# A change to a kernel

A Trainium2 kernel in raw Bass. Each change is traced through the code before it is run; then its result is given, and at the end why.

## The inputs

From the reference program:

~~~python
kernel_name = 'mk_xattn_ffn_d1_seqx_r2_861f9f'
~~~

The reference program's inputs, by name, type and shape:

~~~text
x: float32 [2, 2048, 512]
ctx_1024: float32 [2, 77, 512]
L0_xattn_Wq: float32 [512, 512]
L0_xattn_bq: float32 [512]
L0_xattn_Wk: float32 [512, 512]
L0_xattn_bk: float32 [512]
L0_xattn_Wv: float32 [512, 512]
L0_xattn_bv: float32 [512]
L0_xattn_Wo: float32 [512, 512]
L0_xattn_bo: float32 [512]
L0_ffn_w_gate: float32 [1408, 512]
L0_ffn_w_up: float32 [1408, 512]
L0_ffn_w_down: float32 [512, 1408]
~~~

## The kernel

This version passes the check below. Parts that the changes do not touch are left out, as marked.

~~~python
from contextlib import ExitStack
import numpy as np
import concourse.bass as bass
from concourse import mybir
F32 = mybir.dt.float32
F32R = mybir.dt.float32r
BF16 = mybir.dt.bfloat16
I16 = mybir.dt.int16
ACT = mybir.ActivationFunctionType
ALU = mybir.AluOpType
AX = mybir.AxisListType
P = 128
B, SEQ, E = 2, 2048, 512
CTX = 77
HEADS, HD = 16, 32
FF = 1408
EC = E // P
FC = FF // P
T = B * SEQ // P
# ... lines 20 to 24 left out
S_HEADS = 6
S_PARTS = [(0, 0, 4), (1, 4, 6), (1, 6, 8), (2, 8, 12), (3, 12, 16)]
HALF_HEADS = HEADS // 2
HALF_ROWS = HALF_HEADS * CTX
PV_CHUNKS = -(-HALF_ROWS // P)
VW = HD + 1
def pv_chunk(k):
    lo, hi = k * P, min((k + 1) * P, HALF_ROWS)
    return hi - lo, lo // CTX, (hi - 1) // CTX
PLACED = sum(pv_chunk(k)[2] - pv_chunk(k)[1] + 1 for k in range(PV_CHUNKS))
# ... lines 35 to 44 left out
GU_N = 352
GU = FF // GU_N
HQ_GROUPS = [(0, 4), (4, 8), (8, FC)]
# ... lines 48 to 50 left out
def reached(value):
    return not isinstance(value, int) or value > 0
def bcast(ap, n):
    return ap.unsqueeze(2).to_broadcast([ap.shape[0], ap.shape[1], n])
# ... lines 55 to 57 left out
    def __init__(self, lo=None, hi=None):
        self.cols = slice(lo, hi)
        self.blocks = slice(lo and lo // BLK, hi and hi // BLK)
ALL = Part()
class Quant:
    def __init__(self, ctx, nc, name, n):
        nb = n // BLK
        sb = lambda s, shape, dt=F32: ctx.enter_context(nc.sbuf_tensor(f"{name}_{s}", shape, dt))
        sem = lambda s: ctx.enter_context(nc.semaphore(f"{name}_{s}"))
# ... lines 67 to 73 left out
    def block_max(self, v, src, part=ALL):
        v.tensor_reduce(self.amax[:, part.blocks], blocks(src[:, part.cols]), AX.X, ALU.max,
                        apply_absolute_value=True).then_inc(self.amax_ready, 1)
    def block_scale(self, v, done, factor=1.0 / QMAX, part=ALL):
# ... lines 78 to 80 left out
    def invert(self, v, done, part=ALL):
        v.wait_ge(self.scale_ready, done)
        v.reciprocal(self.inv[:, part.blocks], self.scale[:, part.blocks]).then_inc(self.inv_ready, 1)
    def negate(self, v, done, factor=1.0, part=ALL):
# ... lines 85 to 87 left out
    def divide(self, v, done, src, part=ALL):
# ... lines 89 to 91 left out
    def shift(self, s, done, part=ALL):
        s.wait_ge(self.z_ready, done)
        s.activation(self.magic[:, part.cols], self.z[:, part.cols], ACT.Copy, scale=ULP_SHIFT).then_inc(self.shifted_ready, 1)
    def make_magic(self, v, done, part=ALL):
# ... lines 96 to 98 left out
    def add_magic(self, v, done, part=ALL):
# ... lines 100 to 102 left out
    def take_magic(self, v, done, part=ALL):
# ... lines 104 to 106 left out
    def rescale(self, v, done, out, part=ALL):
# ... lines 108 to 110 left out
def split_matmuls(pe, out, pairs, rhs_slice=None):
    n = len(pairs)
    last = None
    for i, (lh, ll, rh, rl) in enumerate(pairs):
        pe.matmul(out, lh, rh, start=(i == 0), stop=False)
        pe.matmul(out, lh, rl, start=False, stop=False)
        last = pe.matmul(out, ll, rh, start=False, stop=(i == n - 1))
# ... lines 118 to 121 left out
class Setup:
    def __init__(self, nc):
        with ExitStack() as sctx:
            def row(*tiles):
                sctx.enter_context(nc.sbuf_tensor(f"kept_{tiles[0][0]}", [P, KEPT], F32))
                made = [sctx.enter_context(nc.sbuf_tensor(name, shape, F32)) for name, shape in tiles]
                used = sum(int(np.prod(shape[1:])) for _, shape in tiles)
                sctx.enter_context(nc.sbuf_tensor(f"left_{tiles[0][0]}", [P, ROOM - used], F32))
                return made
# ... lines 131 to 138 stand in the diff
        self.setup = Setup(nc)
        self.wguh, self.wgul = sb("wguh", [P, EC, 2 * FF], F32R), sb("wgul", [P, EC, 2 * FF], F32R)
        self.ident = sb("ident", [P, P])
        self.half_neg, self.eps = sb("half_neg", [P, 1]), sb("eps", [P, 1])
        self.minus_one, self.over_qmax = sb("minus_one", [P, 1]), sb("over_qmax", [P, 1])
        self.xin = sb("xin", [P, RING, E])
# ... lines 145 to 148 left out
        self.xn_ps = ctx.enter_context(nc.psum_tensor("xn_ps", [P, 512], F32))
        self.x1_stored, self.wd_stored = ctx.enter_context(nc.semaphore("x1_stored")), ctx.enter_context(nc.semaphore("wd_stored"))
GU_PIECES = 2 * FC
PIECES = GU_PIECES + FC
class FfnInput:
    def __init__(self, ctx, nc, k):
        sb = lambda name, shape: ctx.enter_context(nc.sbuf_tensor(name, shape, F32))
        sem = lambda name: ctx.enter_context(nc.semaphore(name))
# ... lines 157 to 165 left out
    def x1(self, t):
        return self.k.xin[:, (t + T) % RING, :]
# ... lines 168 to 171 left out
    def norm_stats(self, dve, t):
        dve.wait_ge(self.x1_loaded, 16 * (t + 1))
        dve.bn_stats(self.stats[:], self.x1(t)).then_inc(self.stats_ready, 1)
        dve.wait_ge(self.stats_ready, 1)
        dve.wait_ge(self.stats_ready, t + 1)
        dve.bn_aggr(self.mv[:], self.stats[:]).then_inc(self.mv_ready, 1)
# ... lines 178 to 193 left out
    def block_max(self, dve, t):
        dve.wait_ge(self.xc_ready, t + 1)
        self.quant.block_max(dve, self.k.xn[:])
# ... lines 197 to 207 left out
    def transpose(self, pe, t):
        pe.wait_ge(self.xq_ready, t + 1)
        if reached(t):
            pe.wait_ge(self.xql_ready, t)
        for c in range(EC):
            last = pe.transpose(self.k.xn_ps[:, c * P:(c + 1) * P], self.k.w_q[:, c * P:(c + 1) * P], self.k.ident[:])
        last.then_inc(self.xqT_done, 1)
    def high(self, act, t):
        act.wait_ge(self.xqT_done, t + 1)
        act.activation(self.k.xnh[:].rearrange("p c k -> p (c k)"), self.k.xn_ps[:], ACT.Copy).then_inc(self.xqh_ready, 1)
    def low(self, dve, t):
        dve.wait_ge(self.xqh_ready, t + 1)
        dve.tensor_tensor(self.k.xnl[:].rearrange("p c k -> p (c k)"), self.k.xn_ps[:],
                          self.k.xnh[:].rearrange("p c k -> p (c k)").bitcast(F32), ALU.subtract).then_inc(self.xql_ready, 1)
def attention(nc, k, f, x, ctx_in, Wq, bq, Wk, bk, Wv, bv, Wo, bo, w_gate, w_up, w_down, x1_dram, wd_dram):
    with ExitStack() as ctx:
        sb = lambda name, shape, dt=F32: ctx.enter_context(nc.sbuf_tensor(name, shape, dt))
        ps = lambda name, shape: ctx.enter_context(nc.psum_tensor(name, shape, F32))
        sem = lambda name: ctx.enter_context(nc.semaphore(name))
        TP = 3
        ident = k.ident
        ident16 = sb("ident16", [P, P], BF16)
        mask = sb("mask", [P, CTX], BF16)
# ... lines 231 to 236 stand in the diff
        xin, xn, xnh, xnl, w_q, wquant, xn_ps = k.xin, k.xn, k.xnh, k.xnl, k.w_q, k.quant, k.xn_ps
        w_in = sb("w_in", [P, 2, E])
        x_loaded, piece_loaded, v_placed = sem("x_loaded"), sem("piece_loaded"), sem("v_placed")
        stats = sb("stats", [P, 6])
        mv = sb("mv", [P, 2])
# ... lines 242 to 248 stand in the diff
            kp = sps("kp", [P, 2, 512])
            sps("under_s", [P, 512])
            tp = sps("tp", [P, TP, E])
        q = sb("q", [P, E])
# ... lines 253 to 258 left out
        x1 = sb("x1", [P, 2, E])
        woh, wol = sb("woh", [P, EC, E], F32R), sb("wol", [P, EC, E], F32R)
        att = sb("att", [P, E])
        ath, atl = sb("ath", [P, EC, P], F32R), sb("atl", [P, EC, P], F32R)
        wd_out = sb("wd_out", [P, 2, 2, E], F32R)
        q_ps = ps("q_ps", [P, 512])
# ... lines 265 to 277 stand in the diff
        xb_ready = sem("xb_ready")
        xnT_done, xnh_ready, xnl_ready = sem("xnT_done"), sem("xnh_ready"), sem("xnl_ready")
        q_done, q_copied, qT_done, q_ready = sem("q_done"), sem("q_copied"), sem("qT_done"), sem("q_ready")
        s_done, smax_ready, nsmax_ready, probs_ready = (sem(n) for n in ("s_done", "smax_ready", "nsmax_ready", "probs_ready"))
        pT_done, pT_ready = sem("pT_done"), sem("pT_ready")
        pv_done, rsum_ready, att_ready = sem("pv_done"), sem("rsum_ready"), sem("att_ready")
        atT_done, ath_ready, atl_ready = sem("atT_done"), sem("ath_ready"), sem("atl_ready")
        wo_done, x1_ready, x1_stored = sem("wo_done"), sem("x1_ready"), k.x1_stored
        wq_ready, wT_done = sem("wq_ready"), sem("wT_done")
# ... lines 287 to 289 left out
        LAST = T + 1
# ... lines 291 to 305 left out
        def _(sp):
# ... lines 307 to 315 left out
            def load_piece(n):
# ... lines 317 to 320 left out
                if n < GU_PIECES:
                    src = (w_gate, w_up)[n // FC].rearrange("(f p) d -> f p d", p=P)[n % FC]
                    dst = w_in[:, n % 2, :]
                else:
                    c = n - GU_PIECES
                    src = w_down.rearrange("(r p) f -> p r f", p=P)[:, :, c * P:(c + 1) * P]
                    dst = w_in[:, n % 2, :].rearrange("p (r f) -> p r f", f=P)
                sp.dma_start(dst, src).then_inc(piece_loaded, 16)
            def store_piece(n):
# ... lines 330 to 332 left out
                if c >= 1:
                    sp.wait_ge(wd_stored, 16 * c)
# ... lines 335 to 350 stand in the diff
            for t in range(2, RING):
# ... lines 352 to 366 stand in the diff
                store(t)
                if t + RING < T:
                    load(t + RING)
                else:
                    f.load(sp, t + RING - T, x1_t[t + RING - T])
# ... lines 372 to 374 left out
        def _(pool):
            def row_scale(t):
                pool.wait_ge(mv_ready, t + 1)
                if reached(t):
                    pool.wait_ge(rstd_ready, t)
                pool.tensor_tensor(veps[:], mv[:, 1:2], k.eps[:], ALU.add).then_inc(veps_ready, 1)
                pool.wait_ge(veps_ready, t + 1)
                pool.tensor_tensor(rstd[:], veps[:], k.half_neg[:], ALU.pow).then_inc(rstd_ready, 1)
# ... lines 383 to 385 left out
            def divide_piece(n):
                wquant.divide(pool, n + 1, w_in[:, n % 2, :])
            def rescale_piece(n):
                if reached(n):
                    pool.wait_ge(wT_done, n)
                wquant.rescale(pool, n + 1, w_q[:]).then_inc(wq_ready, 1)
# ... lines 392 to 398 left out
            pool.memset(ident[:], 0.0).then_inc(ident_zero, 1)
            pool.memset(mask[:], 0.0).then_inc(ident_zero, 1)
            pool.wait_ge(ident_zero, 2)
            pool.affine_select(out=ident[:], in_=ident[:], compare_op=ALU.not_equal, fill=1.0, base=0,
                               pattern=[[-1, P]], channel_multiplier=1).then_inc(ident_ready, 1)
            pool.affine_select(out=mask[:], in_=mask[:], compare_op=ALU.is_ge, fill=MASKED, base=0,
                               pattern=[[-1, CTX]], channel_multiplier=1).then_inc(const_ready, 1)
            pool.memset(k.half_neg[:], -0.5).then_inc(const_ready, 1)
            pool.memset(k.eps[:], LN_EPS).then_inc(pool_consts, 1)
# ... lines 408 to 430 stand in the diff
                f.scalars(pool, t)
        @block.tensor
        def _(pe):
# ... lines 434 to 442 stand in the diff
                            pe.wait_ge(wtl_ready, lows_of(n - TP + 1))
                    if i == 3 and n % TP < 2:
                        pe.wait_ge(v_ready, n % TP + 1)
                    for c in range(EC):
# ... lines 447 to 474 stand in the diff
                if reached(a):
                    pe.wait_ge(q_ready, a)
# ... lines 477 to 481 left out
            def transpose_q(a):
                pe.wait_ge(q_copied, a + 1)
                for c in range(EC):
                    last = pe.transpose(q_ps[:, c * P:(c + 1) * P], q[:, c * P:(c + 1) * P], ident[:])
                last.then_inc(qT_done, 1)
            def transpose_piece(n):
                pe.wait_ge(wq_ready, n + 1)
                if isinstance(n, int):
                    pe.wait_ge(xnl_ready, (1, 2, 2)[n] if n < 3 else min(n, T))
                    if n == 2:
                        pe.wait_ge(wl_ready, 2)
                else:
                    pe.wait_ge(xnl_ready, n)
                for c in range(4):
                    last = pe.transpose(xn_ps[:, c * P:(c + 1) * P], w_q[:, c * P:(c + 1) * P], ident[:])
                last.then_inc(wT_done, 1)
            def transpose_att(t):
# ... lines 499 to 501 left out
                for c in range(EC):
                    last = pe.transpose(w_ps[:, c * P:(c + 1) * P], att[:, c * P:(c + 1) * P], ident[:])
                last.then_inc(atT_done, 1)
            def transpose_probs(t):
                pe.wait_ge(probs_ready, S_BANKS * (t + 1))
                for i in range(2 * PV_CHUNKS):
                    half, c = divmod(i, PV_CHUNKS)
                    rows = pv_chunk(c)[0]
# ... lines 510 to 513 left out
            def transpose_xn(t):
# ... lines 515 to 519 left out
                for c in range(EC):
                    last = pe.transpose(xn_ps[:, c * P:(c + 1) * P], xn[:, c * P:(c + 1) * P], ident[:])
# ... lines 522 to 527 left out
            def scores(a):
# ... lines 529 to 535 left out
                for i, (c, h0, h1) in enumerate(S_PARTS):
# ... lines 537 to 541 left out
                    last = pe.matmul(out, qt[:, c, :], kbd[:, b, c, (h0 % 4) * CTX:(h0 % 4 + h1 - h0) * CTX],
                                     start=not causal, stop=True)
                    if i in (1, 3, 4):
                        last.then_inc(s_done, 1)
            def probs_v(t):
                pe.wait_ge(pT_ready, S_BANKS * (t + 1))
                if reached(t):
                    pe.wait_ge(att_ready, 2 * t)
                b = t // TB
                if not reached(t):
# ... lines 552 to 557 stand in the diff
                        i = half * PV_CHUNKS + c
                        last = pe.matmul(o_ps[:, half, h0 * VW:(h1 + 1) * VW], probsT[0:rows, i, :],
                                         vbd[0:rows, b, half, c, 0:(h1 - h0 + 1) * VW],
                                         start=(c == 0), stop=(c == PV_CHUNKS - 1), skip_group_check=True)
                    last.then_inc(pv_done, 1)
# ... lines 563 to 568 stand in the diff
                    transpose_probs(a - 1)
                if valid(a):
# ... lines 571 to 587 left out
            weight_transposed(1)
            transpose_xn(0)
# ... lines 590 to 604 stand in the diff
            def att_high(t):
                act.wait_ge(atT_done, t + 1)
                if reached(t):
                    act.wait_ge(wo_done, t)
                act.activation(ath[:].rearrange("p c k -> p (c k)"), w_ps[:], ACT.Copy).then_inc(ath_ready, 1)
# ... lines 610 to 614 left out
            def piece_high(n, down):
                act.wait_ge(wT_done, n + 1)
                if down:
                    c = n - GU_PIECES
                    if isinstance(c, int) and c >= 2:
                        act.wait_ge(wd_stored, 16 * (c - 1))
                    if not isinstance(c, int):
                        act.wait_ge(wd_stored, 16 * (c - 1))
                    dst = wd_out[:, c % 2, 0, :].rearrange("p (c k) -> p c k", k=P)
                else:
                    dst = k.wguh[:, :, bass.ds(n * P, P)]
                act.activation(dst, xn_ps[:].rearrange("p (c k) -> p c k", k=P), ACT.Copy).then_inc(wh_ready, 1)
# ... lines 627 to 639 left out
            def exps(t):
                if reached(t):
                    act.wait_ge(pT_done, S_BANKS * t)
                for bank in range(S_BANKS):
                    act.wait_ge(nsmax_ready, S_BANKS * t + bank + 1)
                    heads = range(bank * S_HEADS, min((bank + 1) * S_HEADS, HEADS))
                    for h in heads:
                        o = (h % S_HEADS) * CTX
                        last = act.activation(probs[:, h * CTX:(h + 1) * CTX], s_ps[:, bank, o:o + CTX], ACT.Exp,
                                              bias=nsmax[:, h:h + 1], scale=SCALE)
                    last.then_inc(probs_ready, 1)
            def iteration(a, n, down=None):
                down = n >= GU_PIECES if isinstance(n, int) else down
# ... lines 653 to 671 left out
                if piece(n):
                    piece_high(n, down)
                if first_input(a, 0):
                    act.wait_ge(q_done, T)
                    f.high(act, 0)
            def weight_high(i):
# ... lines 678 to 712 stand in the diff
        @block.vector
        def _(dve):
            def att_low(t):
# ... lines 716 to 718 left out
                dve.tensor_tensor(atl[:].rearrange("p c k -> p (c k)"), w_ps[:],
                                  ath[:].rearrange("p c k -> p (c k)").bitcast(F32), ALU.subtract).then_inc(atl_ready, 1)
            def q_bias(t):
                dve.wait_ge(qT_done, t + 1)
                if reached(t):
                    dve.wait_ge(s_done, S_BANKS * t)
                dve.tensor_tensor(qt[:], q_ps[:].rearrange("p (c k) -> p c k", k=P), bcast(bqc[:], P), ALU.add).then_inc(q_ready, 1)
# ... lines 726 to 735 left out
            def score_max(t):
                if reached(t):
                    dve.wait_ge(probs_ready, S_BANKS * t)
                for bank in range(S_BANKS):
                    h0, h1 = bank * S_HEADS, min((bank + 1) * S_HEADS, HEADS)
                    dve.wait_ge(s_done, S_BANKS * t + bank + 1)
                    dve.tensor_reduce(smax[:, h0:h1],
                                      s_ps[:, bank, 0:(h1 - h0) * CTX].rearrange("p (h s) -> p h s", s=CTX),
                                      AX.X, ALU.max).then_inc(smax_ready, 1)
                    dve.wait_ge(smax_ready, S_BANKS * t + bank + 1)
                    dve.tensor_scalar(nsmax[:, h0:h1], smax[:, h0:h1], -SCALE, None, ALU.mult).then_inc(nsmax_ready, 1)
# ... lines 747 to 757 left out
            def norm_stats(t):
                dve.wait_ge(x_loaded, 16 * (t + 1))
                dve.bn_stats(stats[:], xin[:, t % RING, :]).then_inc(stats_ready, 1)
                dve.wait_ge(stats_ready, 1)
                dve.wait_ge(stats_ready, t + 1)
                dve.bn_aggr(mv[:], stats[:]).then_inc(mv_ready, 1)
            def norm_apply(t):
                dve.wait_ge(rstd_ready, t + 1)
                if reached(t):
                    dve.wait_ge(xnT_done, t)
                dve.tensor_scalar(xn[:], xin[:, t % RING, :], mv[:, 0:1], rstd[:, 0:1],
                                  ALU.subtract, ALU.mult).then_inc(xn_ready, 1)
            def piece_low(n, down):
                dve.wait_ge(wh_ready, n + 1)
                if down:
                    c = n - GU_PIECES
                    high, low = (wd_out[:, c % 2, i, :].rearrange("p (c k) -> p c k", k=P) for i in range(2))
                else:
                    high, low = (w[:, :, bass.ds(n * P, P)] for w in (k.wguh, k.wgul))
                dve.tensor_tensor(low, xn_ps[:].rearrange("p (c k) -> p c k", k=P), high.bitcast(F32),
                                  ALU.subtract).then_inc(wl_ready, 1)
            def iteration(a, n, down=None):
# ... lines 780 to 826 left out
                if piece(n):
                    piece_low(n, down)
                if first_input(a, 0):
                    f.low(dve, 0)
            def biases():
                dve.wait_ge(small_done, 1)
# ... lines 833 to 838 stand in the diff
                    dve.wait_ge(wth_ready, n + 1)
                    dve.tensor_tensor(lo[:, n % EC, :], tp[:, n % TP, :], hi[:, n % EC, :].bitcast(F32),
                                      ALU.subtract).then_inc(wtl_ready, 1)
            def piece_scales(n):
                dve.wait_ge(piece_loaded, 16 * (n + 1))
                wquant.block_max(dve, w_in[:, n % 2, :])
                if reached(n):
                    dve.wait_ge(wq_ready, n)
                wquant.block_scale(dve, n + 1)
                wquant.invert(dve, n + 1)
                wquant.negate(dve, n + 1)
            def piece_rounded(n):
                wquant.make_magic(dve, n + 1)
                wquant.add_magic(dve, n + 1)
                wquant.take_magic(dve, n + 1)
            dve.wait_ge(ident_ready, 1)
# ... lines 855 to 878 stand in the diff
def feed_forward(nc, k, f, x1_dram, wd_dram, st_dram, out):
    with ExitStack() as ctx:
        sb = lambda name, shape, dt=F32: ctx.enter_context(nc.sbuf_tensor(name, shape, dt))
        sem = lambda name: ctx.enter_context(nc.semaphore(name))
        ident = k.ident
        wd = sb("wd", [P, 2, FC, E], F32R)
        silu = sb("silu", [P, 2, GU_N])
        hid = sb("hid", [P, FF])
        hqf = sb("hqf", [P, FC, P])
        hqh, hql = sb("hqh", [P, FC, P], F32R), sb("hql", [P, FC, P], F32R)
        y = sb("y", [P, 2, E])
        hquant = Quant(ctx, nc, "hquant", FF)
# ... lines 891 to 895 left out
        ps = lambda name, shape: ctx.enter_context(nc.psum_tensor(name, shape, F32))
        g_ps = ps("g_ps", [P, 2, 512])
        u_ps = ps("u_ps", [P, 2, 512])
        hq_ps = ps("hq_ps", [P, 2, 4, P])
        d_ps = ps("d_ps", [P, E])
        wd_loaded = sem("wd_loaded")
        xqh, xql, xquant = k.xnh, k.xnl, k.quant
        gate_done, up_done, silu_ready, hid_ready = (sem(n) for n in ("gate_done", "up_done", "silu_ready", "hid_ready"))
        cols_ready, rows_done, rows_ready = sem("cols_ready"), sem("rows_done"), sem("rows_ready")
        rows_stored, wide_loaded, hgt_loaded = sem("rows_stored"), sem("wide_loaded"), sem("hgt_loaded")
        hqf_ready, hqh_ready, hql_ready = sem("hqf_ready"), sem("hqh_ready"), sem("hql_ready")
        last_ready, lastT_done, lasth_ready, lastl_ready = (sem(n) for n in (
            "last_ready", "lastT_done", "lasth_ready", "lastl_ready"))
        down_done, y_ready, y_stored = sem("down_done"), sem("y_ready"), sem("y_stored")
        x1_t = x1_dram.rearrange("(t p) d -> t p d", p=P)
        out_t = out.rearrange("b (t p) d -> (b t) p d", p=P)
        NG = len(HQ_GROUPS)
        END = T - 1
        lasth, lastl = (w[:, 0, 0:FF].rearrange("p (c k) -> p c k", k=P) for w in (k.wguh, k.wgul))
        FIRST_PART, LAST_PART = Part(None, 2 * GU_N), Part(2 * GU_N, None)
        def looped(t):
# ... lines 917 to 930 stand in the diff
        def _(sp):
            def store(t):
                sp.wait_ge(y_ready, t + 1)
# ... lines 934 to 970 left out
        def _(pe):
# ... lines 972 to 988 left out
            def scales_transposed(t):
# ... lines 990 to 992 left out
                pe.transpose(hq_ps[0:FB, 0, 0, :], scale_cols[:], ident[:]).then_inc(rows_done, 1)
            def last_transposed(g):
                pe.wait_ge(last_ready, 1 if g == 0 else 2)
                if g < 2:
                    pe.wait_ge(rows_ready, END)
                else:
                    pe.wait_ge(lastl_ready, g - 1)
                c0, c1 = HQ_GROUPS[g]
# ... lines 1001 to 1024 stand in the diff
                    up(a, 0)
                if looped(a - 1):
# ... lines 1027 to 1031 left out
                    up(a, 2)
                    gate(a, 3)
                if valid(a + 1):
# ... lines 1035 to 1048 stand in the diff
                act.wait_ge(gate_done, GU * t + c + 1)
                if reached(GU * t + c - 1):
                    act.wait_ge(hid_ready, GU * t + c - 1)
                act.activation(silu[:, c % 2, :], g_ps[:, c % 2, 0:GU_N], ACT.Silu).then_inc(silu_ready, 1)
            def turn_scales(t):
                act.wait_ge(hquant.scale_ready, t + 1)
                if reached(t):
                    act.wait_ge(rows_done, t)
                act.activation(scale_cols[:].rearrange("p (b c) -> p b c", c=FC),
                               hquant.scale[:].rearrange("p (c b) -> p b c", c=FC), ACT.Copy).then_inc(cols_ready, 1)
            def scale_rows_out(t):
                act.wait_ge(rows_done, t + 1)
                if reached(t):
                    act.wait_ge(rows_stored, 16 * t)
# ... lines 1063 to 1071 stand in the diff
                act.activation(lasth[:, c0:c1, :], hq_ps[:, g % 2, 0:c1 - c0, :], ACT.Copy).then_inc(lasth_ready, 1)
            def iteration(a):
                if valid(a + 1) and reached(a):
                    f.centre(act, a + 1)
# ... lines 1076 to 1083 stand in the diff
                    hq_high(a - 2)
                if valid(a):
                    silu_of_gate(a, 0)
# ... lines 1087 to 1091 left out
                if is_end(a):
                    hquant.shift(act, T, FIRST_PART)
                if valid(a):
                    silu_of_gate(a, 3)
# ... lines 1096 to 1105 stand in the diff
                dve.wait_ge(silu_ready, GU * t + c + 1)
                dve.wait_ge(up_done, GU * t + c + 1)
                dve.tensor_tensor(hid[:, c * GU_N:(c + 1) * GU_N], u_ps[:, c % 2, 0:GU_N], silu[:, c % 2, :],
                                  ALU.mult).then_inc(hid_ready, 1)
            def grid(t):
                dve.wait_ge(hquant.sum_ready, t + 1)
                if reached(t):
                    dve.wait_ge(hgt_loaded, 16 * t)
                dve.scalar_tensor_tensor(out=hg[:], in0=hquant.magic[:], scalar=ULP_FLOOR, in1=hquant.z[:],
                                         op0=ALU.max, op1=ALU.subtract).then_inc(hquant.grid_ready, 1)
            def hq_full(t):
                dve.wait_ge(hgt_loaded, 16 * (t + 1))
                dve.wait_ge(wide_loaded, 16 * (P // BLK) * (t + 1))
# ... lines 1119 to 1132 stand in the diff
                hquant.divide(dve, done, hid[:], part)
            def round_last(part, done):
                hquant.make_magic(dve, done, part)
                hquant.add_magic(dve, done, part)
                hquant.take_magic(dve, done, part)
                hquant.rescale(dve, done, hquant.z[:], part).then_inc(last_ready, 1)
            def add_residual(t):
# ... lines 1140 to 1146 stand in the diff
                if h:
                    hquant.block_max(dve, hid[:])
                if x:
                    f.norm_stats(dve, a + 1)
                if h:
                    if reached(a - 1):
                        dve.wait_ge(cols_ready, a - 1)
                    hquant.block_scale(dve, done)
# ... lines 1155 to 1162 stand in the diff
                    add_residual(a - 3)
                if x:
                    f.block_max(dve, a + 1)
# ... lines 1166 to 1183 left out
                if looped(a - 2):
                    hq_low(a - 2)
                if valid(a):
                    gate_times_up(a, 2)
# ... lines 1188 to 1206 stand in the diff
    st_dram = nc.dram_tensor("st_dram", (P // BLK, FC * P), F32, kind="Internal").ap()
    with ExitStack() as ctx:
        k = Shared(ctx, nc)
        f = FfnInput(ctx, nc, k)
        attention(nc, k, f, x, ctx_in, Wq, bq, Wk, bk, Wv, bv, Wo, bo, w_gate, w_up, w_down, x1_dram, wd_dram)
# ... lines 1212 to 1228 left out
~~~

## The check

Each version is built for the chip and then run in the instruction-level simulator with its race detector on. The run must end, and the outputs must be finite and agree with the reference within bounds. A version can fail by a data race, a semaphore race, a deadlock, NaN or inf, wrong values, a read of memory that it has not written, or a refusal by the build. The simulator fills memory that was never written with NaN and refuses most reads of bytes that still belong to an earlier tile.

## Change 1, to the kernel above

~~~diff
--- before.py
+++ after.py
@@ -131,8 +131,7 @@
             self.w_nat = [row((f"w_nat{i}", [P, EC, E]))[0] for i in range(4)]
             self.wkt, self.wvt = row(("wkt", [P, EC, E]))[0], row(("wvt", [P, EC, E]))[0]
             self.cin, self.ctxT = row(("cin", [CTX, B, E]), ("ctxT", [P, EC, B, CTX]))
-            self.bk_row, self.bv_row, self.bias_nat, self.ones = row(
-                ("bk_row", [1, E]), ("bv_row", [1, E]), ("bias_nat", [EC, P]), ("ones", [1, B * CTX]))
+            self.bv_all, self.bias_nat = row(("bv_all", [CTX, E]), ("bias_nat", [EC, 2, P]))
 class Shared:
     def __init__(self, ctx, nc):
         sb = lambda name, shape, dt=F32: ctx.enter_context(nc.sbuf_tensor(name, shape, dt))
@@ -231,6 +230,7 @@
         vext = sb("vext", [CTX, B, 2, HALF_HEADS, VW])
         wqh, wql = sb("wqh", [P, EC, E], F32R), sb("wql", [P, EC, E], F32R)
         bqc = sb("bqc", [P, EC])
+        bkc = sb("bkc", [P, EC])
         bo_all = sb("bo_all", [P, E])
         kbd = sb("kbd", [P, B, EC, 4 * CTX])
         vbd = sb("vbd", [P, B, 2, PV_CHUNKS, PV_HEADS * VW])
@@ -242,7 +242,7 @@
         veps = sb("veps", [P, 1])
         rstd = sb("rstd", [P, 1])
         w_nat, wkt, wvt, cin, ctxT = k.setup.w_nat, k.setup.wkt, k.setup.wvt, k.setup.cin, k.setup.ctxT
-        bk_row, bv_row, bias_nat, ones = k.setup.bk_row, k.setup.bv_row, k.setup.bias_nat, k.setup.ones
+        bv_all, bias_nat = k.setup.bv_all, k.setup.bias_nat
         with ExitStack() as sctx:
             sps = lambda name, shape, dt=F32: sctx.enter_context(nc.psum_tensor(name, shape, dt))
             sps("under_q", [P, 512])
@@ -265,13 +265,13 @@
         s_ps = ps("s_ps", [P, S_BANKS, 512])
         o_ps = ps("o_ps", [P, 2, 512])
         w_ps = ps("w_ps", [P, 512])
-        w_loaded, in_loaded, bias_loaded = [sem(f"w_loaded{i}") for i in range(4)], sem("in_loaded"), sem("bias_loaded")
+        w_loaded, in_loaded = [sem(f"w_loaded{i}") for i in range(5)], sem("in_loaded")
         ident_zero, ident_ready, const_ready = sem("ident_zero"), sem("ident_ready"), sem("const_ready")
         wt_done, wth_ready, wtl_ready = sem("wt_done"), sem("wth_ready"), sem("wtl_ready")
         small_done, small_ready = sem("small_done"), sem("small_ready")
         k_done, kbd_ready = sem("k_done"), sem("kbd_ready")
         v_done, v_ready = sem("v_done"), sem("v_ready")
-        rows_loaded = sem("rows_loaded")
+        rows_loaded, bv_loaded = sem("rows_loaded"), sem("bv_loaded")
         zeroed, pool_consts = sem("zeroed"), sem("pool_consts")
         stats_ready, mv_ready, veps_ready, rstd_ready, xn_ready = (sem(n) for n in (
             "stats_ready", "mv_ready", "veps_ready", "rstd_ready", "xn_ready"))
@@ -335,16 +335,18 @@
                 sp.dma_start(wd_dram[:, :, c, :], wd_out[:, c % 2].bitcast(F32)).then_inc(wd_stored, 16)
             def load_weight(i, w):
                 sp.dma_start(w_nat[i][:], w.rearrange("(c p) d -> p c d", p=P)).then_inc(w_loaded[i], 16)
-            load_weight(0, Wk)
+            for d, loaded in ((0, w_loaded[0]), (E // 2, w_loaded[4])):
+                sp.dma_start(w_nat[0][:, :, d:d + E // 2],
+                             Wk.rearrange("(c p) d -> p c d", p=P)[:, :, d:d + E // 2]).then_inc(loaded, 16)
             sp.dma_start(cin[:], ctx_in.rearrange("b s d -> s b d")).then_inc(in_loaded, 16)
-            sp.dma_start(bias_nat[:], bq.rearrange("(c p) -> c p", p=P)).then_inc(in_loaded, 16)
-            for dst, row in ((bk_row, bk), (bv_row, bv)):
-                sp.dma_start(dst[:], row.rearrange("(a n) -> a n", a=1)).then_inc(bias_loaded, 16)
+            for i, row in enumerate((bq, bk)):
+                sp.dma_start(bias_nat[:, i, :], row.rearrange("(c p) -> c p", p=P)).then_inc(in_loaded, 16)
             load(0)
             load_weight(1, Wq)
             load_piece(0)
             load(1)
             load_weight(2, Wv)
+            sp.dma_start(bv_all[:], bv.rearrange("(a n) -> a n", a=1).to_broadcast(bv_all.shape)).then_inc(bv_loaded, 16)
             sp.dma_start(bo_all[:], bo.rearrange("(a n) -> a n", a=1).to_broadcast(bo_all.shape)).then_inc(rows_loaded, 16)
             load_piece(1)
             load_weight(3, Wo)
@@ -352,15 +354,16 @@
                 load(t)
             load_piece(2)
             load_piece(3)
-            sp.wait_ge(v_ready, B)
             sp.wait_ge(const_ready, 3)
             sp.wait_ge(zeroed, 2)
-            for c in range(PV_CHUNKS):
-                rows, h0, h1 = pv_chunk(c)
-                for h in range(h0, h1 + 1):
-                    lo, hi = max(h * CTX, c * P), min((h + 1) * CTX, c * P + rows)
-                    sp.dma_start(vbd[lo - c * P:hi - c * P, :, :, c, (h - h0) * VW:(h - h0 + 1) * VW],
-                                 vext[lo - h * CTX:hi - h * CTX, :, :, h, :]).then_inc(v_placed, 16)
+            for b in range(B):
+                sp.wait_ge(v_ready, b + 1)
+                for c in range(PV_CHUNKS):
+                    rows, h0, h1 = pv_chunk(c)
+                    for h in range(h0, h1 + 1):
+                        lo, hi = max(h * CTX, c * P), min((h + 1) * CTX, c * P + rows)
+                        sp.dma_start(vbd[lo - c * P:hi - c * P, b, :, c, (h - h0) * VW:(h - h0 + 1) * VW],
+                                     vext[lo - h * CTX:hi - h * CTX, b, :, h, :]).then_inc(v_placed, 16)
             for t in range(T):
                 if t + 4 < PIECES:
                     load_piece(t + 4)
@@ -408,23 +411,22 @@
             pool.memset(k.minus_one[:], -1.0).then_inc(pool_consts, 1)
             pool.memset(k.over_qmax[:], 1.0 / QMAX).then_inc(pool_consts, 1)
             pool.memset(vext[:, :, :, :, HD:VW], 1.0).then_inc(const_ready, 1)
-            pool.memset(ones[:], 1.0).then_inc(const_ready, 1)
             pool.memset(kbd[:], 0.0).then_inc(zeroed, 1)
             pool.memset(vbd[:], 0.0).then_inc(zeroed, 1)
-            pool.wait_ge(const_ready, 4)
+            pool.wait_ge(const_ready, 3)
             pool.wait_ge(pool_consts, 3)
             row_scale(0)
+            row_scale(1)
             divide_piece(0)
-            row_scale(1)
             rescale_piece(0)
+            divide_piece(1)
             pool.wait_ge(rows_loaded, 16)
             add_bias(0)
+            rescale_piece(1)
+            row_scale(2)
+            divide_piece(2)
             add_bias(1)
-            divide_piece(1)
-            row_scale(2)
-            rescale_piece(1)
             add_bias(2)
-            divide_piece(2)
             rescale_piece(2)
             run(pool, iteration, 1)
             for t in range(2):
@@ -434,9 +436,9 @@
             def lows_of(n):
                 return max(0, min(n - EC, EC)) + max(0, n - 3 * EC)
             def weight_transposed(i):
-                pe.wait_ge(w_loaded[i], 16)
                 for d in range(EC):
                     n = i * EC + d
+                    pe.wait_ge(w_loaded[4 if i == 0 and d >= EC // 2 else i], 16)
                     if n >= TP:
                         pe.wait_ge(wth_ready, n - TP + 1)
                         if reached(lows_of(n - TP + 1)):
@@ -447,28 +449,28 @@
                         last = pe.transpose(tp[:, n % TP, c * P:(c + 1) * P], w_nat[i][:, c, d * P:(d + 1) * P], ident[:])
                     last.then_inc(wt_done, 1)
             def biases():
-                pe.wait_ge(in_loaded, 16 * 2)
+                pe.wait_ge(in_loaded, 16 * 3)
                 for b in range(B):
                     for c in range(EC):
                         pe.transpose(kp[:, b, c * P:c * P + CTX], cin[:, b, c * P:(c + 1) * P], ident[0:CTX, 0:CTX])
-                pe.transpose(s_ps[:, 2, 0:EC], bias_nat[:], ident[0:EC, 0:EC]).then_inc(small_done, 1)
+                for i in range(2):
+                    last = pe.transpose(s_ps[:, 2, 8 * i:8 * i + EC], bias_nat[:, i, :], ident[0:EC, 0:EC])
+                last.then_inc(small_done, 1)
             def keys():
-                pe.wait_ge(small_ready, 2)
+                pe.wait_ge(small_ready, 3)
                 pe.wait_ge(wth_ready, EC)
-                pe.wait_ge(bias_loaded, 16 * 2)
-                pe.wait_ge(const_ready, 4)
                 for c in range(EC):
                     out = kp[:, c // 2, (c % 2) * 256:(c % 2) * 256 + B * CTX]
                     for d in range(EC):
-                        pe.matmul(out, wkt[:, d, c * P:(c + 1) * P], ctxT[:, d, :, :].rearrange("p b s -> p (b s)"),
-                                  start=(d == 0), stop=False)
-                    last = pe.matmul(out, bk_row[0:1, c * P:(c + 1) * P], ones[0:1, :], start=False, stop=True)
+                        last = pe.matmul(out, wkt[:, d, c * P:(c + 1) * P],
+                                         ctxT[:, d, :, :].rearrange("p b s -> p (b s)"),
+                                         start=(d == 0), stop=(d == EC - 1))
                 last.then_inc(k_done, 1)
             def values(b):
                 pe.wait_ge(wth_ready, 3 * EC)
                 for d in range(EC):
-                    pe.matmul(o_ps[0:CTX, b, :], ctxT[:, d, b, :], wvt[:, d, :], start=(d == 0), stop=False)
-                pe.matmul(o_ps[0:CTX, b, :], ones[0:1, 0:CTX], bv_row[0:1, :], start=False, stop=True).then_inc(v_done, 1)
+                    last = pe.matmul(o_ps[0:CTX, b, :], ctxT[:, d, b, :], wvt[:, d, :], start=(d == 0), stop=(d == EC - 1))
+                last.then_inc(v_done, 1)
             def project_q(a):
                 pe.wait_ge(xnh_ready, a + 1)
                 pe.wait_ge(xnl_ready, a + 1)
@@ -552,6 +554,8 @@
                     pe.wait_ge(v_placed, 16 * PLACED)
                     pe.wait_ge(wth_ready, 4 * EC)
                     pe.wait_ge(wtl_ready, 2 * EC)
+                elif isinstance(t, int) and t == 1:
+                    pe.wait_ge(v_placed, 16 * B * PLACED)
                 for half in range(2):
                     for c in range(PV_CHUNKS):
                         rows, h0, h1 = pv_chunk(c)
@@ -563,6 +567,8 @@
             def iteration(a, n, down=None):
                 if valid(a):
                     project_q(a)
+                if isinstance(a, int) and a == 1:
+                    transpose_piece(2)
                 if valid(a - 2):
                     transpose_att(a - 2)
                 if valid(a - 1):
@@ -590,15 +596,14 @@
             keys()
             project_q(0)
             weight_transposed(2)
-            transpose_piece(0)
             transpose_q(0)
             values(0)
+            transpose_piece(0)
+            scores(0)
             transpose_xn(1)
-            scores(0)
             values(1)
+            transpose_piece(1)
             weight_transposed(3)
-            transpose_piece(1)
-            transpose_piece(2)
             run(pe, iteration, 1)
         @block.scalar
         def _(act):
@@ -678,35 +683,18 @@
                 for n in range(i * EC, (i + 1) * EC):
                     act.wait_ge(wt_done, n + 1)
                     act.activation((wkt, wqh, wvt, woh)[i][:, n % EC, :], tp[:, n % TP, :], ACT.Copy).then_inc(wth_ready, 1)
-            def keys():
-                act.wait_ge(k_done, 1)
-                act.wait_ge(zeroed, 1)
-                for b in range(B):
-                    for i in range(4):
-                        r = slice(i * HD, (i + 1) * HD)
-                        last = act.activation(
-                            kbd[r, b, :, i * CTX:(i + 1) * CTX],
-                            kp[r].rearrange("p a (c s) -> p (a c) s", c=2)[:, :, b * CTX:(b + 1) * CTX], ACT.Copy)
-                last.then_inc(kbd_ready, 1)
-            def values(b):
-                act.wait_ge(v_done, b + 1)
-                act.activation(vext[:, b, :, :, 0:HD].rearrange("s a h d -> s (a h) d"),
-                               o_ps[0:CTX, b, :].rearrange("s (h d) -> s h d", d=HD), ACT.Copy).then_inc(v_ready, 1)
             weight_high(0)
             weight_high(1)
             xn_high(0)
             wquant.shift(act, 1)
-            keys()
             q_copy(0)
             weight_high(2)
             piece_high(0, False)
-            values(0)
+            wquant.shift(act, 2)
             xn_high(1)
-            wquant.shift(act, 2)
             exps(0)
-            values(1)
+            piece_high(1, False)
             weight_high(3)
-            piece_high(1, False)
             wquant.shift(act, 3)
             piece_high(2, False)
             run(act, iteration, 1)
@@ -833,6 +821,26 @@
                 dve.tensor_copy(ctxT[:].rearrange("p c b s -> p b c s"),
                                 kp[:].rearrange("p b (c s) -> p b c s", s=P)[:, :, :, 0:CTX]).then_inc(small_ready, 1)
                 dve.tensor_copy(bqc[:], s_ps[:, 2, 0:EC]).then_inc(small_ready, 1)
+                dve.tensor_copy(bkc[:], s_ps[:, 2, 8:8 + EC]).then_inc(small_ready, 1)
+            def keys():
+                dve.wait_ge(k_done, 1)
+                dve.wait_ge(zeroed, 1)
+                dve.wait_ge(small_ready, 3)
+                for b in range(B):
+                    for i in range(4):
+                        r = slice(i * HD, (i + 1) * HD)
+                        last = dve.tensor_tensor(
+                            kbd[r, b, :, i * CTX:(i + 1) * CTX],
+                            kp[r].rearrange("p a (c s) -> p (a c) s", c=2)[:, :, b * CTX:(b + 1) * CTX],
+                            bcast(bkc[r, :], CTX), ALU.add)
+                last.then_inc(kbd_ready, 1)
+            def values(b):
+                if b == 0:
+                    dve.wait_ge(bv_loaded, 16)
+                dve.wait_ge(v_done, b + 1)
+                dve.tensor_tensor(vext[:, b, :, :, 0:HD].rearrange("s a h d -> s (a h) d"),
+                                  o_ps[0:CTX, b, :].rearrange("s (h d) -> s h d", d=HD),
+                                  bv_all[:].rearrange("s (h d) -> s h d", d=HD), ALU.add).then_inc(v_ready, 1)
             def weight_low(i):
                 hi, lo = ((wqh, wql), (woh, wol))[i // 2]
                 for n in range(i * EC, (i + 1) * EC):
@@ -855,24 +863,27 @@
             dve.tensor_copy(ident16[:], ident[:])
             norm_stats(0)
             biases()
-            piece_scales(0)
             norm_apply(0)
-            norm_stats(1)
             weight_low(1)
             xn_low(0)
+            norm_stats(1)
+            piece_scales(0)
+            keys()
+            norm_apply(1)
             piece_rounded(0)
-            norm_apply(1)
+            q_bias(0)
             piece_scales(1)
-            q_bias(0)
+            values(0)
             piece_low(0, False)
+            piece_rounded(1)
+            score_max(0)
             xn_low(1)
-            piece_rounded(1)
             norm_stats(2)
-            score_max(0)
+            piece_scales(2)
+            values(1)
             norm_apply(2)
+            piece_low(1, False)
             weight_low(3)
-            piece_scales(2)
-            piece_low(1, False)
             piece_rounded(2)
             piece_low(2, False)
             run(dve, iteration, 1)
@@ -917,14 +928,23 @@
             return not isinstance(t, int) or 0 <= t < END
         def is_end(t):
             return isinstance(t, int) and t == END
-        LAST = T + 2
+        def is_pen(t):
+            return isinstance(t, int) and t == END - 1
         LOOP_FROM, LOOP_TO = 4, T - 1
+        MID = HQ_GROUPS[1][1]
+        penh, penl = (w[:, 1, 0:FF].rearrange("p (c k) -> p c k", k=P) for w in (k.wguh, k.wgul))
+        def high_of(t):
+            return lasth if is_end(t) else penh if is_pen(t) else hqh[:]
+        def low_of(t):
+            return lastl if is_end(t) else penl if is_pen(t) else hql[:]
+        def sum_of(t):
+            return u_ps[:, 1, :] if is_end(t) else u_ps[:, 0, :] if is_pen(t) else d_ps[:]
         def run(eng, iteration):
             for a in range(LOOP_FROM):
                 iteration(a)
             with eng.Fori(LOOP_FROM, LOOP_TO) as a:
                 iteration(a)
-            for a in range(LOOP_TO, LAST + 1):
+            for a in range(LOOP_TO, T):
                 iteration(a)
         block = ctx.enter_context(nc.Block())
         @block.sync
@@ -1001,24 +1021,28 @@
                 for c in range(c0, c1):
                     transposed = pe.transpose(hq_ps[:, g % 2, c - c0, :], hquant.z[:, c * P:(c + 1) * P], ident[:])
                 transposed.then_inc(lastT_done, 1)
-            def down(t):
-                if reached(t):
-                    pe.wait_ge(y_ready, t)
-                else:
-                    pe.wait_ge(wd_loaded, 16)
-                high, low = (lasth, lastl) if is_end(t) else (hqh, hql)
-                for g, (c0, c1) in enumerate(HQ_GROUPS):
-                    if is_end(t):
-                        pe.wait_ge(lasth_ready, g + 1)
-                        pe.wait_ge(lastl_ready, g + 1)
-                    elif g == 0:
+            def down(t, c0=0, c1=FC):
+                if c0 == 0:
+                    if is_pen(t) or is_end(t):
+                        pe.wait_ge(hid_ready, GU * T)
+                    elif reached(t):
+                        pe.wait_ge(y_ready, t)
+                    else:
+                        pe.wait_ge(wd_loaded, 16)
+                    if not is_end(t):
                         pe.wait_ge(hqh_ready, t + 1)
                         pe.wait_ge(hql_ready, t + 1)
-                    for c in range(c0, c1):
-                        pe.matmul(d_ps[:], high[:, c, :], wd[:, 0, c, :], start=(c == 0), stop=False)
-                        pe.matmul(d_ps[:], high[:, c, :], wd[:, 1, c, :], start=False, stop=False)
-                        summed = pe.matmul(d_ps[:], low[:, c, :], wd[:, 0, c, :], start=False, stop=(c == FC - 1))
-                summed.then_inc(down_done, 1)
+                high, low, total = high_of(t), low_of(t), sum_of(t)
+                for g, (first, end) in enumerate(HQ_GROUPS):
+                    for c in range(max(first, c0), min(end, c1)):
+                        if is_end(t) and c == first:
+                            pe.wait_ge(lasth_ready, g + 1)
+                            pe.wait_ge(lastl_ready, g + 1)
+                        pe.matmul(total, high[:, c, :], wd[:, 0, c, :], start=(c == 0), stop=False)
+                        pe.matmul(total, high[:, c, :], wd[:, 1, c, :], start=False, stop=False)
+                        summed = pe.matmul(total, low[:, c, :], wd[:, 0, c, :], start=False, stop=(c == FC - 1))
+                if c1 == FC:
+                    summed.then_inc(down_done, 1)
             def iteration(a):
                 if valid(a):
                     gate(a, 0)
@@ -1035,14 +1059,15 @@
                     f.transpose(pe, a + 1)
                 if valid(a):
                     up(a, 3)
-                if is_end(a - 1):
-                    last_transposed(0)
-                    last_transposed(1)
                 if valid(a - 2):
                     down(a - 2)
-                if is_end(a - 1):
-                    last_transposed(2)
             run(pe, iteration)
+            last_transposed(0)
+            down(END - 1, 0, MID)
+            last_transposed(1)
+            last_transposed(2)
+            down(END - 1, MID, FC)
+            down(END)
         @block.scalar
         def _(act):
             def silu_of_gate(t, c):
@@ -1063,9 +1088,11 @@
                 act.activation(scale_rows[:], hq_ps[0:FB, 0, 0, :], ACT.Copy).then_inc(rows_ready, 1)
             def hq_high(t):
                 act.wait_ge(hqf_ready, t + 1)
-                if reached(t):
+                if is_pen(t):
+                    act.wait_ge(up_done, GU * T)
+                elif reached(t):
                     act.wait_ge(down_done, t)
-                act.activation(hqh[:], hqf[:], ACT.Copy).then_inc(hqh_ready, 1)
+                act.activation(high_of(t), hqf[:], ACT.Copy).then_inc(hqh_ready, 1)
             def last_high(g):
                 act.wait_ge(lastT_done, g + 1)
                 c0, c1 = HQ_GROUPS[g]
@@ -1076,8 +1103,6 @@
                 if looped(a - 1):
                     turn_scales(a - 1)
                     hquant.shift(act, a)
-                if is_end(a - 1):
-                    hquant.shift(act, T + 1, LAST_PART)
                 if valid(a + 1) and reached(a):
                     xquant.shift(act, PIECES + a + 2)
                 if looped(a - 2):
@@ -1096,10 +1121,12 @@
                 if valid(a + 1):
                     act.wait_ge(up_done, GU * (a + 1))
                     f.high(act, a + 1)
-                if is_end(a - 1):
-                    for g in range(NG):
-                        last_high(g)
             run(act, iteration)
+            hq_high(END - 1)
+            last_high(0)
+            hquant.shift(act, T + 1, LAST_PART)
+            last_high(1)
+            last_high(2)
         @block.vector
         def _(dve):
             def gate_times_up(t, c):
@@ -1119,14 +1146,13 @@
                 dve.tensor_tensor(hqf[:], hgt[:], scale_wide[:], ALU.mult).then_inc(hqf_ready, 1)
             def hq_low(t):
                 dve.wait_ge(hqh_ready, t + 1)
-                dve.tensor_tensor(hql[:], hqf[:], hqh[:].bitcast(F32), ALU.subtract).then_inc(hql_ready, 1)
+                dve.tensor_tensor(low_of(t), hqf[:], high_of(t).bitcast(F32), ALU.subtract).then_inc(hql_ready, 1)
             def last_low(g):
                 dve.wait_ge(lasth_ready, g + 1)
                 c0, c1 = HQ_GROUPS[g]
                 dve.tensor_tensor(lastl[:, c0:c1, :], hq_ps[:, g % 2, 0:c1 - c0, :], lasth[:, c0:c1, :].bitcast(F32),
                                   ALU.subtract).then_inc(lastl_ready, 1)
-            def quantise_last(part, done):
-                hquant.block_max(dve, hid[:], part)
+            def divide_last(part, done):
                 hquant.block_scale(dve, done, part=part)
                 hquant.invert(dve, done, part=part)
                 hquant.negate(dve, done, part=part)
@@ -1140,7 +1166,7 @@
                 dve.wait_ge(down_done, t + 1)
                 if reached(t - 1):
                     dve.wait_ge(y_stored, 16 * (t - 1))
-                dve.tensor_tensor(y[:, t % 2, :], d_ps[:], f.x1(t), ALU.add).then_inc(y_ready, 1)
+                dve.tensor_tensor(y[:, t % 2, :], sum_of(t), f.x1(t), ALU.add).then_inc(y_ready, 1)
             def iteration(a):
                 h, x = looped(a - 1), valid(a + 1) and reached(a)
                 done = a
@@ -1155,8 +1181,6 @@
                     hquant.invert(dve, done)
                     hquant.negate(dve, done)
                     hquant.divide(dve, done, hid[:])
-                if is_end(a - 1):
-                    quantise_last(LAST_PART, T + 1)
                 if looped(a - 2):
                     hq_full(a - 2)
                 if valid(a - 3):
@@ -1188,19 +1212,27 @@
                 if is_end(a):
                     dve.wait_ge(hid_ready, GU * a + 2)
                     dve.wait_ge(cols_ready, END)
-                    quantise_last(FIRST_PART, T)
+                    hquant.block_max(dve, hid[:], FIRST_PART)
+                    divide_last(FIRST_PART, T)
                     round_last(FIRST_PART, T)
+                    hq_full(END - 1)
                 if valid(a):
                     gate_times_up(a, 3)
                 if valid(a + 1):
                     f.low(dve, a + 1)
-                if is_end(a - 1):
-                    round_last(LAST_PART, T + 1)
-                    for g in range(NG):
-                        last_low(g)
                 if valid(a):
                     dve.wait_ge(hid_ready, GU * (a + 1))
             run(dve, iteration)
+            hquant.block_max(dve, hid[:], LAST_PART)
+            hq_low(END - 1)
+            divide_last(LAST_PART, T + 1)
+            last_low(0)
+            round_last(LAST_PART, T + 1)
+            add_residual(T - 3)
+            last_low(1)
+            last_low(2)
+            add_residual(T - 2)
+            add_residual(T - 1)
 def program(nc, x, ctx_in, Wq, bq, Wk, bk, Wv, bv, Wo, bo, w_gate, w_up, w_down, out):
     x1_dram = nc.dram_tensor("x1_dram", (B * SEQ, E), F32, kind="Internal").ap()
     wd_dram = nc.dram_tensor("wd_dram", (P, 2, FC, E), F32, kind="Internal").ap()
~~~

### Trace

1. Hunks in order.
- Setup: `bk_row`, `bv_row` and `ones` go; `bv_all` [77, 512] and `bias_nat` [4, 2, 128] come. `bkc` [P, 4] is new.
- Semaphores: `w_loaded` has five, `bias_loaded` goes, `bv_loaded` comes.
- SP: Wk is loaded in two halves, bq and bk go into `bias_nat`, bv is broadcast, and the `vext` to `vbd` placement is split by batch.
- Pool: order changed, `const_ready` goes to 3.
- PE: bias matmuls dropped, new order, `v_placed` waits at t = 0 and t = 1, `transpose_piece(2)` moved into iteration 1.
- ACT loses `keys` and `values`; DVE gains them with bias adds, and its order changes.
- Feed-forward: LAST removed, penultimate tile placed in `wguh`/`wgul` row 1, sums in `u_ps` banks, tail straightened.

2. Setup space. The new row uses 512 + 256 = 768 floats. The old one used 512 + 512 + 128 + 154 = 1306. `left_` absorbs the difference, since its size is ROOM − used, and `bkc` adds 16 bytes. Growth is small.

3. Wk halves. Does any transpose read an unloaded half? For i = 0, d = 0,1 reads columns 0..255 behind `w_loaded[0]`; d = 2,3 reads columns 256..511 behind `w_loaded[4]`. Each semaphore has one DMA. Closed by `pe.wait_ge(w_loaded[4 if i == 0 and d >= EC // 2 else i], 16)`.

4. Biases. `in_loaded` gets cin, bq and bk, 48 in total, and PE waits 48. The two transposes write `s_ps[:, 2, 0:4]` and `[8:12]`; nothing accumulates, so clearing the bank's bits costs nothing. DVE copies both, `small_ready` reaches 3, and PE's `keys` waits 3.

5. Keys on DVE. Shapes: `kp[r]` gives [32, 4, 77], `bcast(bkc[r, :], CTX)` gives [32, 4, 77], and the output is the same. One operand is PSUM and one is SBUF, which the VectorE rule allows (at most one tensor input from PSUM). The wait on `small_ready` 3 covers `bkc`. Bias per partition p of chunk c is bk[c*128+p], matching the old row matmul.

6. Bank aliasing. With `under_q`, `kp` (two banks), `under_s` and `tp` (three), the later `q_ps`, `s_ps` (three), `o_ps` (two) and `w_ps` put `o_ps` half b over `tp` slot b. `values(b)` waits `wth_ready` 12, so ACT has read the Wv slots; `weight_transposed(3)` waits `v_ready` 1 for slot 0 and 2 for slot 1, now incremented by DVE, the reader. The waits inside `scores` are left out (529 to 535); they decide whether `kp` is read before `s_ps` is rewritten.

7. Prologue deadlock? PE runs keys, project_q(0), weights 2, transpose_q(0), values(0), piece 0, scores(0), xn(1), values(1), piece 1, weights 3. DVE runs keys, norm_apply(1), rounded 0, q_bias(0), scales 1, values(0), piece_low 0, rounded 1, score_max(0), xn_low(1), stats 2, scales 2, values(1). ACT runs weights 2, piece_high 0, shift 2, xn_high(1), exps(0), piece_high 1, weights 3. `rounded 0` needs ACT's shift 1, which precedes q_copy. `piece_scales(1)` needs `wq_ready` 1 from Pool after rounded 0. `transpose_piece(1)` needs `wq_ready` 2 and `xnl_ready` 2, both fed earlier. `transpose_piece(2)` in iteration 1 needs `wl_ready` 2, from DVE piece_low 1. No cycle is visible in the printed lines.

8. The placement. HALF_ROWS = 616, PV_CHUNKS = 5. Heads per chunk: rows 0..127 give 0..1 (2); 128..255 give 1..3 (3); 256..383 give 3..4 (2); 384..511 give 4..6 (3); 512..615 give 6..7 (2). PLACED = 12. SP now issues 12 DMAs for b = 0 after `v_ready` 1 and 12 for b = 1 after `v_ready` 2, all with `.then_inc(v_placed, 16)`.

9. Can `pe.wait_ge(v_placed, 16 * PLACED)`, that is 192, be met by b = 1's increments? SP's only wait between the groups is `sp.wait_ge(v_ready, b + 1)`. `v_ready` 2 comes from DVE `values(1)`, behind `v_done` 2, from PE `values(1)`, which waits for `wth_ready` 12. None of those waits on `v_placed`. So b = 1's DMAs may be in flight while b = 0's are unfinished.

10. Is completion order guaranteed by the SP queue? The Trainium skill's DMA page says completion is not FIFO per issuing engine, and that two DMAs in flight sharing one semaphore let a later one's early engine completions fill the count. HWDGE also posts 16 − k at once for small k. The destinations here have row counts such as 77, 51 and 26, so k is often below 16: 77 gives k = 11, so 5 arrive immediately. PE could see 192 with a b = 0 DMA unfinished, and `probs_v(0)` would read `vbd[.., 0, ..]` early.

11. Does any other wait cover it? PE at t = 0 also waits `wth_ready` 16 and `wtl_ready` 8, neither tied to the DMAs. In the old form all 12 DMAs preceded a wait for the full 192, so no foreign increment existed. The code elsewhere spaces such sharing: `store_piece` has `if c >= 1: sp.wait_ge(wd_stored, 16 * c)`, and Wk's second half got its own semaphore. The placement has neither. The wait at t = 1 for 384 is the full total and is sound, but comes after the first read.

12. Batch 1 use: `b = t // TB` with t ≥ 1 is behind the 384 wait. Fine.

13. Values on DVE: `bv_loaded` has one DMA; `vext` ones come from Pool, and SP waits `const_ready` 3 before placement. Pool's three increments are mask, half_neg and vext ones, consistent with the removed `ones`.

14. Feed-forward tail. `penh` overwrites `wguh` row 1 only after `up_done` GU*T; gates precede the last up on PE. `u_ps` sums start after `hid_ready` GU*T, so both banks are read. `last_transposed(0)` reads columns 0..511, inside FIRST_PART's 704; groups 1 and 2 wait `last_ready` 2. DVE order `divide_last`, `last_low(0)`, `round_last` matches ACT's `last_high(0)`, shift, `last_high(1)`. `down(END)` uses `u_ps` bank 1, apart from bank 0. No fault appears.

15. Weighing. The prologue order and the tail hold on the printed lines. The one open fault is `v_placed`: the wait for 192 at the first `probs_v` can be met by increments of b = 1's DMAs. It is present on every build, since no wait orders the two groups, and the race detector should name it as a semaphore race; the data race on `vbd` is its consequence. The forecast is a semaphore race.

Verdict before the run: it fails with a semaphore race (chance of passing: 12 in 100).

### Result

The version failed with a semaphore race.

~~~text
SemaphoreRace: PE (I-917) waits for semaphore $125 v_placed >= 192, which can be met by SP (I-83) (incremented it to 16), SP (I-84) (incremented it to 32), SP (I-85) (incremented it to 48), SP (I-86) (incremented it to 64), SP (I-87) (incremented it to 80), SP (I-88) (incremented it to 96), SP (I-89) (incremented it to 112), SP (I-90) (incremented it to 128), SP (I-91) (incremented it to 144), SP (I-92) (incremented it to 160), SP (I-93) (incremented it to 176), SP (I-94) (incremented it to 192) and also by SP (I-96) (incremented it to 208), SP (I-97) (incremented it to 224), SP (I-98) (incremented it to 240), SP (I-99) (incremented it to 256), SP (I-100) (incremented it to 272), SP (I-101) (incremented it to 288), SP (I-102) (incremented it to 304), SP (I-103) (incremented it to 320), SP (I-104) (incremented it to 336), SP (I-105) (incremented it to 352), SP (I-106) (incremented it to 3
~~~

## Trying a fix

Steps 9 and 10 found it: SP I-83 to I-94 are batch 0's twelve placements, reaching 192; I-96 onwards are batch 1's, on the same `v_placed`. The message is cut at I-106. Batch 1 needs its own semaphore, which keeps the early start.

~~~diff
--- before.py
+++ after.py
@@ -238,4 +238,5 @@
         w_in = sb("w_in", [P, 2, E])
         x_loaded, piece_loaded, v_placed = sem("x_loaded"), sem("piece_loaded"), sem("v_placed")
+        v1_placed = sem("v1_placed")
         stats = sb("stats", [P, 6])
         mv = sb("mv", [P, 2])
@@ -364,5 +365,5 @@
                         lo, hi = max(h * CTX, c * P), min((h + 1) * CTX, c * P + rows)
                         sp.dma_start(vbd[lo - c * P:hi - c * P, b, :, c, (h - h0) * VW:(h - h0 + 1) * VW],
-                                     vext[lo - h * CTX:hi - h * CTX, b, :, h, :]).then_inc(v_placed, 16)
+                                     vext[lo - h * CTX:hi - h * CTX, b, :, h, :]).then_inc((v_placed, v1_placed)[b], 16)
             for t in range(T):
                 if t + 4 < PIECES:
@@ -556,5 +557,5 @@
                     pe.wait_ge(wtl_ready, 2 * EC)
                 elif isinstance(t, int) and t == 1:
-                    pe.wait_ge(v_placed, 16 * B * PLACED)
+                    pe.wait_ge(v1_placed, 16 * PLACED)
                 for half in range(2):
                     for c in range(PV_CHUNKS):
~~~

Each semaphore now receives exactly twelve increments of 16, and each PE wait asks for all 192, so no foreign increment can meet it. Batch 0 and batch 1 occupy disjoint parts of `vbd`. The patch adds one semaphore and no memory. The remaining risk is a second fault that this race hid, in the reordered prologue or the feed-forward tail, where several guarding lines are left out; the printed waits there look sound. Chance of passing: 83 in 100.

The patched version passed the check.

The pass confirms that the two full counts clear the race, and the reordered prologue and feed-forward tail show no second fault in this check; neither was tested alone, and the patched version was not run on a chip. The patch cures the fault. Placement by batch and the early first `probs_v` stay, at the price of one more semaphore.

## Why change 1 failed

Among DMAs that each raise one semaphore by 16, a wait for at least a count that nothing earlier shows reached is safe from an uncounted increment only if that increment is ordered after the wait, or after the increments that the wait counted. Batch 1's are ordered after neither. The Trainium skill's DMA page gives the mechanism, so on a chip too `probs_v(0)` could read stale `vbd` bytes (not run). Before the change the twelve copies covered both batches, so 192 was the full total.

The trace in hindsight. The forecast before the run was right, by the real cause. Steps 9 and 10 decided it, and step 8's PLACED = 12 gives the 192 that the first wait asks for. Recounted, 77 rows give k = 11 and 5 early increments, and 384 at t = 1 is 16·2·12. Step 6 left the `kp` to `s_ps` reuse open because the waits in `scores` were left out; step 7 judged the prologue on printed lines only. The patched version's pass, with those parts unchanged, settles both doubts and step 14's tail for the simulator, not for a chip.

To carry over. When a group of DMAs on one semaphore is split so that a wait needs only the first part, check that the increments of each later DMA on that semaphore are ordered after that wait, or after the increments that it counts; if they are ordered after neither, the partial count does not prove that the first part has landed.
